# A change to a kernel

A Trainium2 kernel in raw Bass. Each change is traced through the code before it is run; then its result is given, and at the end why.

## The inputs

From the reference program:

~~~python
kernel_name = 'mk_macaron_d2_jaxref_r8_3f34ee'
~~~

The reference program's inputs, by name, type and shape:

~~~text
L0_attn_X: float32 [8, 256, 128]
L0_attn_Wq: float32 [128, 1024]
L0_attn_Wk: float32 [128, 256]
L0_attn_Wv: float32 [128, 256]
L0_attn_Wo: float32 [1024, 128]
L0_ffn_Wg: float32 [128, 8]
L0_ffn_bg: float32 [8]
L0_ffn_W0: float32 [8, 128, 512]
L0_ffn_b0: float32 [8, 512]
L0_ffn_W1: float32 [8, 128, 512]
L0_ffn_b1: float32 [8, 512]
L0_ffn_W2: float32 [8, 512, 128]
L0_ffn_b2: float32 [8, 128]
L1_attn_w: float32 [128]
L1_attn_u: float32 [128]
L1_attn_rk: float32 [128]
L1_attn_rv: float32 [128]
L1_attn_rr: float32 [128]
L1_attn_crk: float32 [128]
L1_attn_crr: float32 [128]
L1_attn_Wk: float32 [128, 128]
L1_attn_Wv: float32 [128, 128]
L1_attn_Wr: float32 [128, 128]
L1_attn_Wck: float32 [512, 128]
L1_attn_Wcv: float32 [128, 512]
L1_attn_Wcr: float32 [128, 128]
L1_attn_ln1_g: float32 [128]
L1_attn_ln1_b: float32 [128]
L1_attn_ln2_g: float32 [128]
L1_attn_ln2_b: float32 [128]
L1_ffn_W1: float32 [8, 128, 512]
L1_ffn_b1: float32 [8, 512]
L1_ffn_W2: float32 [8, 512, 128]
L1_ffn_b2: float32 [8, 128]
L1_ffn_gate_W: float32 [128, 8]
L1_ffn_shared_W: float32 [128, 128]
L1_ffn_shared_b: float32 [128]
L1_ffn_gamma: float32 [128]
L1_ffn_beta: float32 [128]
~~~

## The kernel

This version passes the check below. Parts that the changes do not touch are left out, as marked.

~~~python
import concourse.bass as bass
from concourse import mybir
from contextlib import ExitStack
F32 = mybir.dt.float32
R32 = mybir.dt.float32r
U32 = mybir.dt.uint32
I32 = mybir.dt.int32
ALU = mybir.AluOpType
ACT = mybir.ActivationFunctionType
AX = mybir.AxisListType
P = 128
B, T, D = 8, 256, 128
NT = B * T // P
NBLK = 4
TPB = NT // NBLK
BC = TPB * P
E = 8
HC = 4
EPS = 1e-5
TS = P
NTILE = (2 * NT * P + E * (TS - 1)) // TS
NA = -(-NTILE // 2) * 2
SLOTS_BASE = 2 * NT * P
WSLOTS, XSLOTS, PIECES, LAG = 4, 6, 4, 3
PACK = 8
WORDS = -(-NTILE // PACK)
BEHIND = 3
GLU_COLS = 3 * 512 + 2 * HC + 1
MLP_COLS = 2 * 512 + HC + 1
HD, KVH = 64, 4
QW, SINK, WK = 29, 4, 60
QB = -(-T // QW)
KEYS = SINK + WK
ROWS = 4 * QW
LEFT = WK - QW
XAW = LEFT + QB * QW
QPAD = QB * QW
PADS = 8
HIDDEN = -(2.0 ** 126)
ATTN_COLS = 1024 + 256 + 256 + 1024
QCOL, KCOL, VCOL, OCOL = 0, 1024, 1280, 1536
MASKED = -3.0e38
TINY = 1.1754943508222875e-38
KW, VW, RW, CKW, CRW, CVW, RWKV_COLS = 0, 128, 256, 384, 896, 1024, 1536
C_W, C_U, C_RK, C_RV, C_RR, C_CRK, C_CRR, C_G1, C_B1, C_G2, C_B2, N_COLS = range(12)
NEG_INF = -1e38
class Moe:
    def __init__(self, name, gated):
        self.name, self.gated = name, gated
        self.ups = 2 if gated else 1
        self.cols = GLU_COLS if gated else MLP_COLS
        self.bias_lin = self.ups * 512
        self.bias_act = self.bias_lin + HC * (self.ups - 1)
        self.bias_out = self.bias_act + HC
        self.down = self.bias_out + 1
        self.combine_scale = 0.5 if gated else 1.0
        self.func = ACT.Silu if gated else ACT.Gelu
def turns_of(slots, i):
    return len(range(i, NTILE, slots))
def signals_of_one_use(kind, what):
    if kind in ("glu", "mlp"):
        per = {"_up": HC * NTILE, "_act": HC * NTILE, "_hid": HC * NTILE, "_dn": HC * NTILE, "_gT": NTILE, "_xt": NTILE,
               "_yo": NTILE, "_xn_out": 16 * NBLK, "_logits": 1, "_scattered": 16 * NTILE, "_incl": 1, "_offs": 1,
               "_te": 1, "_weights_in": 16 * 3, "_tile_w": NTILE, "_tile_act": NTILE, "_diag": 1, "_rows": 1, "_out_bias": 2, "_onehot": PIECES, "_table": 1, "_idx": 1, "_gap": 1, "_tanh": 1}
        for i in range(XSLOTS):
            per[f"_xg_in{i}"] = 16 * turns_of(XSLOTS, i)
        for b in range(NBLK):
# ... lines 68 to 70 left out
OF_ONE_KIND = ("_act", "_tile_act", "_shared", "_shared_act", "_out_var", "_out_rstd")
class Stage:
    def __init__(self, kind, use, moe_use):
        self.kind, self.use, self.moe_use = kind, use, moe_use
    def shared(self, what):
        return self.kind in ("glu", "mlp") and what not in OF_ONE_KIND
    def __add__(self, what):
        return ("moe" if self.shared(what) else self.kind) + what
    def at(self, what, value):
        return value + (self.moe_use if self.shared(what) else self.use) * signals_of_one_use(self.kind, what)
def later(value):
    return not isinstance(value, int) or value > 0
def build_program(nc, x_in, glu_pack, glu_gate, glu_gate_b, mlp_pack, mlp_gate, mlp_shared, mlp_rows,
                  attn_pack, rwkv_pack, rwkv_cols, out, stages=("glu", "attn", "glu", "mlp", "rwkv", "mlp")):
    ctx = ExitStack()
    with ctx:
        def sb(name, shape, dt=F32):
            return ctx.enter_context(nc.sbuf_tensor(name, shape, dt))
        sems = {}
        def sem(name):
            if name not in sems:
                sems[name] = ctx.enter_context(nc.semaphore(name))
            return sems[name]
# ... lines 94 to 104 left out
        one_minus = sb("one_minus", [P, 5])
        half_u = sb("half_u", [P, 1])
        xn_tok = sb("xn_tok", [P, 2, TPB, D])
        xn_dram = nc.dram_tensor("xn_rows", [NT * P, D], F32)
        v_rows = nc.dram_tensor("v_rows", [2 * NBLK * 2 * XAW, 256], F32)
        y_dram = nc.dram_tensor("y_rows", [2 * NT * P, D], F32)
        banks = [ctx.enter_context(nc.psum_tensor(f"bank{i}", [P, 512], F32)) for i in range(8)]
        TRS = banks[6:8]
        TR = TRS[0]
        YD = [banks[4][:, 0:D], banks[5][:, 0:D]]
        XT = banks[6][:, 0:TS]
        BIAS = banks[2:4]
        OFFS, TOTS, TABLE = banks[4][:, 0:E], banks[4][:, E:2 * E], banks[4][:, 64:64 + NA]
        tri = sb("tri", [P, P])
        ones_sq = sb("ones_sq", [P, P])
        w8 = sb("w8", [P, E])
        not_first = sb("not_first", [P, E, NT])
        iota128 = sb("iota128", [P, P])
        tile_rows = sb("tile_rows", [P, NA])
        tile_at = sb("tile_at", [P, NTILE])
        code = sb("code", [P, 2 * NT])
        gate_raw = {"glu": sb("glu_gate_raw", [P, E]), "mlp": sb("mlp_gate_raw", [P, E])}
        gate_bias = sb("gate_bias", [P, E])
        shared_raw = sb("shared_raw", [P, D + 1])
        shared_row = sb("shared_row", [1, TPB * D])
# ... lines 130 to 141 left out
        upto = sb("upto", [P, E])
        te_cmp = sb("te_cmp", [1, NTILE, E])
        te_f = sb("te_f", [1, WORDS * PACK])
        te_word = sb("te_word", [1, WORDS], F32)
# ... lines 146 to 158 left out
        wo_raw = sb("wo_raw", [P, ATTN_COLS - OCOL])
        ah = sb("attn_hi", [P, OCOL], R32)
        al = sb("attn_lo", [P, OCOL], R32)
        row_at = sb("row_at", [P, 2])
        key_at = sb("key_at", [P, KEYS])
        seen = sb("seen", [P, 3, KEYS])
        def shared_place(*tensors):
            with ExitStack() as place:
                return [place.enter_context(nc.sbuf_tensor(n, s, d)) for n, s, d in tensors]
        eq_a, oh_a, oh_b, xm_tok, xT_sb, all_w, xg, xt, act_ring, hid, yo, y_in, sh_tok, mix_w, cv_w = shared_place(
            ("eq_a", [P, 2 * NT, NA], F32), ("oh_a", [P, 2 * NT, NA], R32), ("oh_b", [P, 2 * NT, P], R32),
            ("xm_tok", [P, NT, D], F32), ("xT_sb", [P, NBLK, BC], F32), ("all_w", [P, E * GLU_COLS], F32),
            ("xg", [P, XSLOTS, D], F32), ("xt", [P, 2, TS], F32), ("act_ring", [P, 4, TS], F32),
            ("hid", [P, 4, TS], F32), ("yo", [P, NTILE, D], F32),
            ("y_in", [P, 2, NT, D], F32), ("sh_tok", [P, NT, D], F32),
            ("mix_w", [P, 2, 1024], F32), ("cv_w", [P, 512], F32))
        xa_h, xa_l, kd, vd, q_sb, k_sb, v_sb, y_sb, scores, probs, probsT, rowmax, rowsum, rowinv, wo_T = shared_place(
            ("xa_hi", [P, BC], R32), ("xa_lo", [P, BC], R32),
            ("kd", [P, 2, 2, XAW], F32), ("vd", [P, 2, TPB, 2, 2, HD], F32),
            ("q_sb", [P, 2, 2 * QB, 2, 4, QW], F32), ("k_sb", [P, 2, 2 * QB, 2, 2, KEYS], F32),
            ("v_sb", [P, 2, 2, QB, 2, P], F32), ("y_sb", [P, 2, 8, QPAD], F32),
            ("scores", [P, 2, 8, KEYS], F32), ("probs", [P, 4, 8, KEYS], F32), ("probsT", [P, 2, 4 * ROWS], F32),
            ("rowmax", [P, 2, 8], F32), ("rowsum", [P, 2, 8], F32), ("rowinv", [P, 4, 8], F32), ("wo_T", [P, BC], F32))
        wt, = shared_place(("weights", [P, WSLOTS, 1024 + 2 * HC], F32))
        out_bias = y_in[:, 1, NT // 2:NT, :].rearrange("p t d -> p (t d)")
        diag = yo[:, NTILE - E:NTILE, :]
        zero_rows = y_in[:, 1, 0:2, :].rearrange("p t d -> p (t d)")
        attn_raw = y_in[:, 0, :, :].rearrange("p t d -> p (t d)")[:, 0:OCOL]
        rwkv_in = y_in[:, 0, :, :].rearrange("p t d -> p (t d)")[:, 0:RWKV_COLS]
        def overlapped(x):
            first = x[:, :, 0:WK]
            return bass.AP(first.tensor, first.offset, [list(first.ap[0]), list(first.ap[1]), [QW, QB], [1, WK]])
        (xa, xb_f, xin, kf, vf, rf, mm, t1, t2, ss, aa, qf, zf, relu, kc, sig, outs) = shared_place(
            ("xa", [P, 2, 2, T + 1], F32), ("xb", [P, 2, 2, T + 1], F32), ("xin", [P, NT, D], F32),
# ... lines 193 to 198 left out
        def prepared(n):
            return n > 0 and order[n][1] == "rwkv" and order[n - 1][1] == "mlp"
        def feeds(n):
            return n + 1 < len(order) and prepared(n + 1)
        def x_done(n):
            return sem("x_loaded") if n < 0 else sem(order[n][0] + "_x_done")
        def x_at(n, blocks):
            return 16 * NBLK if n < 0 else order[n][0].at("_x_done", blocks)
        chain = [0]
        def link(ins):
            chain[0] += 1
            ins.then_inc(sem("dve_chain"), 1)
            nc.vector.wait_ge(sem("dve_chain"), chain[0])
        block = ctx.enter_context(nc.Block())
        def rstd_pool(pool, st, name, n, slot=0):
            pool.wait_ge(sem(st + name + "_var"), st.at(name + "_var", n + 1))
            pool.tensor_tensor(rstd[:, slot, :], var_eps[:, slot, :], neghalf[:, :], ALU.pow).then_inc(
                sem(st + name + "_rstd"), 1)
        def three(pe, dst, w_h, w_l, v_h, v_l, start=True, stop=True):
            nc.tensor.matmul(dst, w_h, v_h, start=start, stop=False)
            nc.tensor.matmul(dst, w_h, v_l, start=False, stop=False)
            return nc.tensor.matmul(dst, w_l, v_h, start=False, stop=stop)
        def moments(v, st, name, src, slot=0):
            for t in range(TPB):
                ins = nc.vector.bn_stats(stats[:, slot, t, :], src(t))
            link(ins)
            for t in range(TPB):
                ins = nc.vector.bn_aggr(meanvar[:, slot, t, :], stats[:, slot, t, :])
            link(ins)
            nc.vector.tensor_scalar_add(var_eps[:, slot, :], meanvar[:, slot, :, 1], EPS).then_inc(
                sem(st + name + "_var"), 1)
        def normalise(v, st, name, src, n, slot=0, dst=None):
            v.wait_ge(sem(st + name + "_rstd"), st.at(name + "_rstd", n + 1))
            dst = dst or (lambda t: xn_tok[:, slot, t, :])
            for t in range(TPB):
                ins = nc.vector.tensor_scalar(dst(t), src(t), meanvar[:, slot, t, 0:1], rstd[:, slot, t:t + 1],
                                              ALU.subtract, ALU.mult)
            return ins
        def layernorm(v, st, name, src, n, dst=None):
            moments(v, st, name, src)
            return normalise(v, st, name, src, n, 0, dst)
        def all_weights(sp, n, st, m):
            pack = (glu_pack if m.gated else mlp_pack).rearrange("p (e c) -> p e c", e=E)
            here = all_w[:, 0:E * m.cols].rearrange("p (e c) -> p e c", e=E)
            up = m.ups * 512
            for first, there, count in ((up, up + 512, m.down - up), (0, 0, up), (m.down, up, 512)):
                sp.dma_start(here[:, :, first:first + count], pack[:, :, there:there + count]).then_inc(
                    sem(st + "_weights_in"), 16)
        def tile_words(eng, st, which=range(WORDS)):
            eng.wait_ge(sem(st + "_te"), st.at("_te", 1))
            return [eng.value_load(te_i[0:1, i:i + 1], min_val=0, max_val=E ** PACK - 1) for i in which]
        def expert(words, j):
            return (words[j // PACK] >> (3 * (j % PACK))) & (E - 1)
        def zero_values(sp):
            sp.wait_ge(sem("zero_rows_set"), 1)
            runs = 2 * NBLK * 2
            for first, count in ((0, LEFT), (LEFT + T, XAW - LEFT - T)):
                sp.dma_start(bass.AP(v_rows, first * 256, [[XAW * 256, runs], [256, count], [1, 256]]),
                             zero_rows[0:runs, :].unsqueeze(1).broadcast_to([runs, count, 256])).then_inc(
                    sem("v_zero"), 16)
        def moe_sp(sp, n, st, m):
# ... lines 260 to 266 left out
            if n == 0:
                zero_values(sp)
            sp.wait_ge(sem(st + "_scattered"), st.at("_scattered", 16 * NTILE))
            if n == 0:
                sp.wait_ge(sem("attn_w_ready"), 2 * OCOL // 512)
# ... lines 272 to 279 left out
        def gather(pool, n, st, m, j):
            slot = j % XSLOTS
            if j >= XSLOTS:
                pool.wait_ge(sem(st + "_gT"), st.at("_gT", j - XSLOTS + 1))
            pool.indirect_dma_start(
                out=xg[:, slot, :], out_offset=None, in_=xn_dram.ap()[:, :],
                in_offset=bass.IndirectOffsetOnAxis(ap=gidx[:, j:j + 1], axis=0)).then_inc(
                sem(st + f"_xg_in{slot}"), 16)
        def scatter(pool, n, st, m, j):
            pool.wait_ge(sem(st + "_yo"), st.at("_yo", j + 1))
            pool.indirect_dma_start(
                out=y_dram.ap()[:, :], out_offset=bass.IndirectOffsetOnAxis(ap=sidx[:, j:j + 1], axis=0),
                in_=yo[:, j, :], in_offset=None, bounds_check=SLOTS_BASE - 1, oob_is_err=False).then_inc(
                sem(st + "_scattered"), 16)
        def attn_weights(pool):
            pool.wait_ge(sem("attn_in"), 16)
            for c in range(OCOL // 512):
                cols = slice(c * 512, (c + 1) * 512)
                pool.tensor_tensor(ah[:, cols], attn_raw[:, cols], one[:, :].broadcast_to([P, 512]),
                                   ALU.mult).then_inc(sem("attn_w_ready"), 1)
                pool.wait_ge(sem("attn_w_ready"), 2 * c + 1)
                pool.tensor_tensor(al[:, cols], attn_raw[:, cols], ah[:, cols].bitcast(F32),
                                   ALU.subtract).then_inc(sem("attn_w_ready"), 1)
        def moe_pool(pool, n, st, m):
# ... lines 304 to 308 left out
            pool.wait_ge(sem(st + "_idx"), st.at("_idx", 1))
            for j in range(XSLOTS):
                gather(pool, n, st, m, j)
            for j in range(NTILE):
                if j + XSLOTS < NTILE:
                    gather(pool, n, st, m, j + XSLOTS)
                if j >= BEHIND:
                    scatter(pool, n, st, m, j - BEHIND)
            for j in range(NTILE - BEHIND, NTILE):
                scatter(pool, n, st, m, j)
            if not m.gated:
                for b in range(NBLK):
                    rstd_pool(pool, st, "_out", b, b % 2)
        def moe_act(act, n, st, m):
            def enter(b):
                act.wait_ge(sem(st + "_xT"), st.at("_xT", b + 1))
                act.activation(xT_sb[:, b, :], TRS[b % 2][:, :], ACT.Copy).then_inc(sem(st + "_xT_sb"), 1)
# ... lines 326 to 328 left out
            act.activation(tanh_gap[:, :], gap[:, :], ACT.Tanh, scale=0.5).then_inc(sem(st + "_tanh"), 1)
            if not m.gated:
                for b in range(NBLK):
                    act.wait_ge(sem(st + "_shared"), st.at("_shared", b + 1))
                    act.activation(sh_tok[:, TPB * b:TPB * (b + 1), :],
                                   banks[b][:, :].rearrange("p (t d) -> p t d", d=D), ACT.Gelu).then_inc(
                        sem(st + "_shared_act"), 1)
            def tile_in(j):
                act.wait_ge(sem(st + "_gT"), st.at("_gT", j + 1))
                if j >= 2:
                    act.wait_ge(sem(st + "_up"), st.at("_up", HC * (j - 1)))
                act.activation(xt[:, j % 2, :], XT, ACT.Copy).then_inc(sem(st + "_xt"), 1)
            def chunk(j, c):
                k = HC * j + c
                act.wait_ge(sem(st + "_up"), st.at("_up", k + 1))
                dst = act_ring if m.gated else hid
                if k >= 4:
                    if m.gated:
                        act.wait_ge(sem(st + "_hid"), st.at("_hid", k - 3))
                    else:
                        act.wait_ge(sem(st + "_dn"), st.at("_dn", k - 3))
                act.activation(dst[:, k % 4, :], banks[k % 4][:, 0:TS], m.func,
                               bias=wt[:, j % WSLOTS, m.bias_act + c:m.bias_act + c + 1]).then_inc(
                    sem(st + ("_act" if m.gated else "_hid")), 1)
            act.wait_ge(sem(st + "_rows"), st.at("_rows", 1))
            for i in range(2):
                act.activation(out_bias[:, 512 * i:512 * i + 512], BIAS[i][:, :], ACT.Copy).then_inc(
                    sem(st + "_out_bias"), 1)
            def tile_weights(j):
                if j >= WSLOTS:
                    act.wait_ge(sem(st + "_hid"), st.at("_hid", HC * (j - WSLOTS + 1)))
                act.activation(wt[:, j % WSLOTS, 0:512], all_w[:, bass.ds(expert(words, j) * m.cols, 512)],
                               ACT.Copy).then_inc(sem(st + "_tile_act"), 1)
            if m.gated:
                words = tile_words(act, st)
                act.wait_ge(sem(st + "_table"), st.at("_table", 1))
                act.wait_ge(sem(st + "_weights_in"), st.at("_weights_in", 16 * 3))
                for j in range(WSLOTS - 1):
                    tile_weights(j)
            tile_in(0)
            for j in range(NTILE):
                chunk(j, 0)
                chunk(j, 1)
                if j + 1 < NTILE:
                    tile_in(j + 1)
                chunk(j, 2)
                if m.gated and j + WSLOTS - 1 < NTILE:
                    tile_weights(j + WSLOTS - 1)
                chunk(j, 3)
        def moe_pe(pe, n, st, m):
            g = "glu" if m.gated else "mlp"
            def enter(b):
                pe.wait_ge(sem(st + "_in_norm"), st.at("_in_norm", b + 1))
                if b >= 2:
                    pe.wait_ge(sem(st + "_xT_sb"), st.at("_xT_sb", b - 1))
                for t in range(TPB):
                    ins = nc.tensor.transpose(TRS[b % 2][:, t * P:(t + 1) * P], xm_tok[:, TPB * b + t, :], ident[:, :])
                ins.then_inc(sem(st + "_xT"), 1)
            def gates(b):
                pe.wait_ge(sem(st + "_xT_sb"), st.at("_xT_sb", b + 1))
                for t in range(TPB):
                    at = (TPB * b + t) * E
                    ins = nc.tensor.matmul(banks[5][:, at:at + E], xT_sb[:, b, t * P:(t + 1) * P], gate_raw[g][:, :],
                                           start=True, stop=True)
                return ins
# ... lines 394 to 401 left out
            ins.then_inc(sem(st + "_logits"), 1)
            if not m.gated:
                for b in range(NBLK):
                    nc.tensor.matmul(banks[b][:, :], ones_sq[0:1, :], shared_row[0:1, :], start=True, stop=False)
                    for t in range(TPB):
                        ins = nc.tensor.matmul(banks[b][:, t * P:(t + 1) * P], xT_sb[:, b, t * P:(t + 1) * P],
                                               shared_raw[:, 0:D], start=False, stop=t == TPB - 1)
                    ins.then_inc(sem(st + "_shared"), 1)
            pe.wait_ge(sem(st + "_incl"), st.at("_incl", 1))
            nc.tensor.matmul(OFFS, tri[:, :], incl[:, :, NT - 1], start=True, stop=True)
            nc.tensor.matmul(TOTS, ones_sq[:, :], incl[:, :, NT - 1], start=True, stop=True).then_inc(
                sem(st + "_offs"), 1)
            words, first = tile_words(pe, st), [0, 0]
            for i in range(PIECES):
                pe.wait_ge(sem(st + "_onehot"), st.at("_onehot", i + 1))
                for q in range(2 * NT // PIECES):
                    u = 2 * NT // PIECES * i + q
                    ins = nc.tensor.matmul(TABLE, oh_b[:, u, :], oh_a[:, u, :], start=u == 0, stop=u == 2 * NT - 1)
            ins.then_inc(sem(st + "_table"), 1)
            pe.wait_ge(sem(st + "_diag"), st.at("_diag", 1))
            if not m.gated:
                pe.wait_ge(sem(st + "_shared_act"), st.at("_shared_act", NBLK))
            for i in range(2):
                ins = nc.tensor.matmul(BIAS[i][:, :], ones_sq[:, :],
                                       diag[:, 4 * i:4 * i + 4, :].rearrange("p e d -> p (e d)"), start=True, stop=True)
            ins.then_inc(sem(st + "_rows"), 1)
            def tile_in(j):
                slot = j % XSLOTS
                pe.wait_ge(sem(st + f"_xg_in{slot}"), st.at(f"_xg_in{slot}", 16 * (j // XSLOTS + 1)))
                if j:
                    pe.wait_ge(sem(st + "_xt"), st.at("_xt", j))
                nc.tensor.transpose(XT, xg[:, slot, :], ident[:, :]).then_inc(sem(st + "_gT"), 1)
            def up(j, c):
                k, slot = HC * j + c, j % WSLOTS
                if c == 0:
                    pe.wait_ge(sem(st + "_xt"), st.at("_xt", j + 1))
                    pe.wait_ge(sem(st + "_tile_w"), st.at("_tile_w", j + 1))
                    if m.gated:
                        pe.wait_ge(sem(st + "_tile_act"), st.at("_tile_act", j + 1))
                if k >= 4:
                    pe.wait_ge(sem(st + "_hid"), st.at("_hid", k - 3))
                elif not m.gated:
                    pe.wait_ge(sem(st + "_shared_act"), st.at("_shared_act", k + 1))
                if m.gated:
                    nc.tensor.matmul(banks[k % 4][:, TS:2 * TS], wt[:, slot, c * P:(c + 1) * P], xt[:, j % 2, :],
                                     start=True, stop=True)
                o = (m.ups - 1) * 512 + c * P
                nc.tensor.matmul(banks[k % 4][:, 0:TS], wt[:, slot, o:o + P], xt[:, j % 2, :],
                                 start=True, stop=True).then_inc(sem(st + "_up"), 1)
            def down(k):
                j, c = k // HC, k % HC
                pe.wait_ge(sem(st + "_hid"), st.at("_hid", k + 1))
                if c == 0 and j >= 2:
                    pe.wait_ge(sem(st + "_yo"), st.at("_yo", j - 1))
                if c == 0:
                    first[j % 2] = pe.snap(expert(words, j) * m.cols + m.down)
                nc.tensor.matmul(YD[j % 2], hid[:, k % 4, :], all_w[:, bass.ds(first[j % 2] + c * P, P)],
                                 start=c == 0, stop=c == HC - 1).then_inc(sem(st + "_dn"), 1)
            tile_in(0)
            for j in range(NTILE):
                for c in range(HC):
                    up(j, c)
                    k = HC * j + c - LAG
                    if k >= 0:
                        down(k)
                    if c == 1 and j + 1 < NTILE:
                        tile_in(j + 1)
            for k in range(HC * NTILE - LAG, HC * NTILE):
                down(k)
        def moe_dve(v, n, st, m):
            def tokens(b):
                return lambda t: x_tok[:, TPB * b + t, :]
            def enter_moments(b):
                v.wait_ge(x_done(n - 1), x_at(n - 1, b + 1))
                moments(v, st, "_in", tokens(b), b % 2)
            def enter_norm(b):
                normalise(v, st, "_in", tokens(b), b, b % 2, lambda t: xm_tok[:, TPB * b + t, :]).then_inc(
                    sem(st + "_in_norm"), 1)
# ... lines 480 to 485 left out
            def by_token(x):
                return x.unsqueeze(1).broadcast_to(wide)
            weights8 = w8[:, :].unsqueeze(2).broadcast_to(wide)
            v.wait_ge(sem(st + "_logits"), st.at("_logits", 1))
            lg = banks[5][:, 0:NT * E].rearrange("p (t e) -> p e t", e=E)
            if m.gated:
                link(nc.vector.tensor_tensor(logits[:, :, :], lg, gate_bias[:, :].unsqueeze(2).broadcast_to(wide),
                                             ALU.add))
# ... lines 494 to 536 left out
            link(nc.vector.tensor_scalar(pos_a[:, :], pos_i[:, :], -P, None, ALU.bitwise_and))
            per = 2 * NT // PIECES
            for i in range(PIECES):
                us = slice(i * per, (i + 1) * per)
                hi, lo = [P, per, NA], [P, per, P]
# ... lines 542 to 549 left out
            spread = [P, E, D]
            biases = all_w[:, 0:E * m.cols].rearrange("p (e c) -> p e c", e=E)[:, :, m.bias_out:m.bias_out + 1]
            nc.vector.tensor_tensor(diag, ident[:, :].unsqueeze(1).broadcast_to(spread), biases.broadcast_to(spread),
                                    ALU.mult).then_inc(sem(st + "_diag"), 1)
# ... lines 554 to 559 left out
            link(nc.vector.tensor_scalar(w_tok[:, 1, :], tanh_gap[:, :], -s, s, ALU.mult, ALU.add))
            if not m.gated:
                for b in range(NBLK):
                    tb = slice(TPB * b, TPB * (b + 1))
                    v.wait_ge(sem(st + "_shared_act"), st.at("_shared_act", b + 1))
                    nc.vector.tensor_scalar_mul(sh_tok[:, tb, :], sh_tok[:, tb, :], 0.5)
                    link(nc.vector.tensor_tensor(x_tok[:, tb, :], x_tok[:, tb, :],
                                                 half_beta[:, :].unsqueeze(1).broadcast_to([P, TPB, D]), ALU.add))
            def chunk(j, c):
                if not m.gated:
                    return
                k = HC * j + c
                v.wait_ge(sem(st + "_act"), st.at("_act", k + 1))
                if k >= 4:
                    v.wait_ge(sem(st + "_dn"), st.at("_dn", k - 3))
                nc.vector.scalar_tensor_tensor(
                    hid[:, k % 4, :], banks[k % 4][:, TS:2 * TS],
                    wt[:, j % WSLOTS, m.bias_lin + c:m.bias_lin + c + 1],
                    act_ring[:, k % 4, :], ALU.add, ALU.mult).then_inc(sem(st + "_hid"), 1)
            def tile_weights(j):
                slot = j % WSLOTS
                if j >= WSLOTS:
                    v.wait_ge(sem(st + "_hid"), st.at("_hid", HC * (j - WSLOTS + 1)))
                first = v.snap(expert(words, j) * m.cols)
                lo, hi = 512 * (m.ups - 1), m.bias_out
                nc.vector.tensor_copy(wt[:, slot, lo:hi], all_w[:, bass.ds(first + lo, hi - lo)]).then_inc(
                    sem(st + "_tile_w"), 1)
            def tile_out(j):
                v.wait_ge(sem(st + "_dn"), st.at("_dn", HC * (j + 1)))
                nc.vector.tensor_tensor(yo[:, j, :], YD[j % 2], out_bias[:, bass.ds(expert(words, j) * D, D)],
                                        ALU.add).then_inc(sem(st + "_yo"), 1)
            for j in range(WSLOTS - 1):
                tile_weights(j)
            words += tile_words(v, st, range(1, WORDS))
            v.wait_ge(sem(st + "_out_bias"), st.at("_out_bias", 2))
            for j in range(NTILE):
                for c in range(HC):
                    chunk(j, c)
                    if c == HC - 1 and j:
                        tile_out(j - 1)
                    if c == 0 and j + WSLOTS - 1 < NTILE:
                        tile_weights(j + WSLOTS - 1)
                if feeds(n) and 8 <= j < 8 + 11:
                    rwkv_weight(j - 8)
            tile_out(NTILE - 1)
            def mixed(b):
                v.wait_ge(sem(st + f"_y_in0{b}"), st.at(f"_y_in0{b}", 16))
                v.wait_ge(sem(st + f"_y_in1{b}"), st.at(f"_y_in1{b}", 16))
                for k in range(2):
                    for t in range(TPB * b, TPB * (b + 1)):
                        onto = x_tok if m.gated else sh_tok
                        ins = nc.vector.scalar_tensor_tensor(onto[:, t, :], y_in[:, k, t, :], w_tok[:, k, t:t + 1],
                                                             onto[:, t, :], ALU.mult, ALU.add)
                    if k == 0:
                        link(ins)
                return ins
            if m.gated:
                for b in range(NBLK):
                    mixed(b).then_inc(x_done(n), 1)
                return
            def out_moments(b):
                link(mixed(b))
                moments(v, st, "_out", lambda t: sh_tok[:, TPB * b + t, :], b % 2)
            def out_norm(b):
                tb = slice(TPB * b, TPB * (b + 1))
                spread = [P, TPB, D]
                link(normalise(v, st, "_out", lambda t: sh_tok[:, TPB * b + t, :], b, b % 2,
                               lambda t: sh_tok[:, TPB * b + t, :]))
                link(nc.vector.tensor_tensor(sh_tok[:, tb, :], sh_tok[:, tb, :],
                                             half_gamma[:, :].unsqueeze(1).broadcast_to(spread), ALU.mult))
                nc.vector.tensor_tensor(x_tok[:, tb, :], x_tok[:, tb, :], sh_tok[:, tb, :], ALU.add).then_inc(
                    x_done(n), 1)
# ... lines 632 to 636 left out
        def attn_items(i):
            return ((), (), ("V0", "V1"), ("K0", "K1"), ("Q0", "Q1"), ("Q2", "Q3"), ("Q4", "Q5"), ("Q6",), ("Q7",))
        ITEMS = [x for slot in attn_items(0) for x in slot]
        NI = len(ITEMS)
        def evacuated(number, by_dve):
            whole, rest = divmod(number, NI)
            mine = [x[0] == "K" if by_dve else x[0] != "K" for x in ITEMS]
            return whole * sum(mine) + sum(mine[:rest])
        PAIRS = NBLK * QB
        VG = 3
        def v_windows(i, s, h, first, count, width, step):
            at = ((h * NBLK + i) * 2 + s) * XAW + first
            return bass.AP(v_rows, at * 256, [[256, width], [step * 256, count], [1, 256]])
# ... lines 650 to 683 left out
            def normal(u):
                pool.wait_ge(sem(st + "_rowinv"), st.at("_rowinv", u + 1))
                pr = probs[0:ROWS, u % 4, :, :]
                pool.tensor_tensor(pr, pr, rowinv[0:ROWS, u % 4, :].unsqueeze(2).broadcast_to([ROWS, 8, KEYS]),
                                   ALU.mult).then_inc(sem(st + "_probs"), 1)
# ... lines 689 to 697 left out
            def enter(i):
                act.wait_ge(sem(st + "_xT"), st.at("_xT", i + 1))
                if i:
                    act.wait_ge(sem(st + "_proj"), st.at("_proj", NI * i))
                act.activation(xa_h[:, :], banks[7][:, :], ACT.Copy).then_inc(sem(st + "_xh"), 1)
# ... lines 703 to 723 left out
            def exponent(u):
                act.wait_ge(sem(st + "_centred"), st.at("_centred", u + 1))
                if u >= 4:
                    act.wait_ge(sem(st + "_probsT"), st.at("_probsT", u - 3))
                act.activation(probs[0:ROWS, u % 4, :, :], scores[0:ROWS, u % 2, :, :], ACT.Exp).then_inc(
                    sem(st + "_exp"), 1)
            def turned(u):
                act.wait_ge(sem(st + "_probsT"), st.at("_probsT", u + 1))
                if u >= 2:
                    act.wait_ge(sem(st + "_y"), st.at("_y", u - 1))
                act.activation(probsT[:, u % 2, :], banks[2 + u % 2][:, 0:4 * ROWS], ACT.Copy).then_inc(
                    sem(st + "_probsT_read"), 1)
            def mixed(u):
                i, q = u // QB, u % QB
                act.wait_ge(sem(st + "_y"), st.at("_y", u + 1))
                if q == 0 and i:
                    act.wait_ge(sem(st + "_wo_T"), st.at("_wo_T", i))
                act.activation(y_sb[:, :, :, q * QW:(q + 1) * QW].rearrange("p s j w -> p (s j) w"),
                               banks[4][:, 0:4 * ROWS].rearrange("p (g w) -> p g w", w=QW), ACT.Copy).then_inc(
                    sem(st + "_y_read"), 1)
            def leave(i):
                act.wait_ge(sem(st + "_wo_T"), st.at("_wo_T", i + 1))
                act.activation(wo_T[:, :], banks[7][:, :], ACT.Copy).then_inc(sem(st + "_wo_T_read"), 1)
# ... lines 747 to 886 left out
            def enter(i):
                v.wait_ge(x_done(n - 1), x_at(n - 1, i + 1))
                if i >= 2:
                    v.wait_ge(sem(st + "_xT"), st.at("_xT", i - 1))
                moments(v, st, "_in", lambda t: x_tok[:, TPB * i + t, :])
                normalise(v, st, "_in", lambda t: x_tok[:, TPB * i + t, :], i, 0,
                          lambda t: xn_tok[:, i % 2, t, :]).then_inc(sem(st + "_in_norm"), 1)
            def low(i):
                v.wait_ge(sem(st + "_xh"), st.at("_xh", i + 1))
                nc.vector.tensor_tensor(xa_l[:, :], banks[7][:, :], xa_h[:, :].bitcast(F32), ALU.subtract).then_inc(
                    sem(st + "_xl"), 1)
# ... lines 898 to 918 left out
            def clear_keys(par, h):
                nc.vector.memset(k_sb[HD * (1 - h):HD * (2 - h), par, :, :, h, :], 0.0).then_inc(sem(st + "_k_pad"), 1)
# ... lines 921 to 930 left out
            def sums(u):
                v.wait_ge(sem(st + "_exp"), st.at("_exp", u + 1))
                link(nc.vector.tensor_reduce(rowsum[0:ROWS, u % 2, :], probs[0:ROWS, u % 4, :, :], AX.X, ALU.add))
                link(nc.vector.tensor_scalar_max(rowsum[0:ROWS, u % 2, :], rowsum[0:ROWS, u % 2, :], TINY))
                if u >= 4:
                    v.wait_ge(sem(st + "_probs"), st.at("_probs", u - 3))
                nc.vector.reciprocal(rowinv[0:ROWS, u % 4, :], rowsum[0:ROWS, u % 2, :]).then_inc(sem(st + "_rowinv"), 1)
            def leave(i):
                v.wait_ge(sem(st + "_wo"), st.at("_wo", i + 1))
                xb = x_tok[:, TPB * i:TPB * (i + 1), :]
                nc.vector.tensor_tensor(xb, xb, banks[7][:, :].rearrange("p (t d) -> p t d", d=D),
                                        ALU.add).then_inc(x_done(n), 1)
# ... lines 943 to 972 left out
        def rwkv_raw(sp):
            sp.dma_start(rwkv_in, rwkv_pack).then_inc(sem("rwkv_in"), 16)
        def rwkv_weight(i):
            nc.vector.wait_ge(sem("rwkv_in"), 16)
            if i < 10:
                side, j = divmod(i, 5)
                lo, hi = ((KW, VW), (VW, RW), (RW, CKW), (CKW, CRW), (CRW, CVW))[j]
                scale = mix_cols[:, C_RK + j:C_RK + j + 1] if side == 0 else one_minus[:, j:j + 1]
                ins = nc.vector.tensor_scalar_mul(mix_w[:, side, lo:hi], rwkv_in[:, lo:hi], scale)
            else:
                ins = nc.vector.tensor_scalar_mul(cv_w[:, :], rwkv_in[:, CVW:RWKV_COLS], 0.5)
            ins.then_inc(sem("rwkv_w_ready"), 1)
        def rwkv_sp(sp, n, st, m):
            if not prepared(n):
                if n:
                    sp.wait_ge(x_done(n - 1), x_at(n - 1, NBLK))
                rwkv_raw(sp)
        def seqs(b):
            return slice(2 * b, 2 * b + 2)
        def two(ap):
            return ap.rearrange("p (s t) -> p s t", s=2)
# ... lines 994 to 996 left out
            def first_powers(b):
                pool.wait_ge(sem(st + "_in_var"), st.at("_in_var", b + 1))
                pool.tensor_tensor(rstd2[:, b % 2, :, :], var2[:, b % 2, :, :],
                                   neghalf[:, :].unsqueeze(1).broadcast_to([P, 2, TPB]), ALU.pow).then_inc(
                    sem(st + "_in_rstd"), 1)
            def residual(b):
                pool.wait_ge(sem(st + "_in_rstd"), st.at("_in_rstd", b + 1))
                for t in range(TPB):
                    ins = pool.tensor_scalar(xin[:, TPB * b + t, :], x_tok[:, TPB * b + t, :], meanvar[:, b % 2, t, 0:1],
                                             rstd2[:, b % 2, 0, t:t + 1], ALU.subtract, ALU.mult)
                ins.then_inc(sem(st + "_xin"), 1)
            def sum_and_difference(b):
                pool.wait_ge(sem(st + "_aa"), st.at("_aa", b + 1))
                pool.tensor_tensor(zf[:, seqs(b), :], vf[:, seqs(b), :], aa[:, seqs(b), 0:T], ALU.subtract)
                pool.tensor_tensor(vf[:, seqs(b), :], vf[:, seqs(b), :], aa[:, seqs(b), 0:T], ALU.add).then_inc(
                    sem(st + "_va"), 1)
            def second_power(b):
                rstd_pool(pool, st, "_ln2", b, 2)
            def outer_residual(b):
                pool.wait_ge(sem(st + "_x1"), st.at("_x1", b + 1))
                xb, x1 = x_tok[:, TPB * b:TPB * (b + 1), :], xin[:, TPB * b:TPB * (b + 1), :]
                pool.tensor_tensor(xb, xb, x1, ALU.add).then_inc(sem(st + "_x_x1"), 1)
# ... lines 1019 to 1030 left out
        def rwkv_act(act, n, st, m):
            def enter(b):
                act.wait_ge(sem(st + "_xaT"), st.at("_xaT", b + 1))
                if b >= 2:
                    act.wait_ge(sem(st + "_kvr"), st.at("_kvr", 3 * (b - 1)))
                act.activation(xa[:, b % 2, :, 1:T + 1], two(banks[6][:, :]), ACT.Identity, scale=mix_cols[:, C_G1:C_G1 + 1],
                               bias=mix_cols[:, C_B1:C_B1 + 1]).then_inc(sem(st + "_xa"), 1)
            def take(b, j):
                dst, scale = ((kf, 1.0), (vf, 0.25), (rf, 1.0))[j]
                act.wait_ge(sem(st + "_kvr"), st.at("_kvr", 3 * b + j + 1))
                act.activation(dst[:, seqs(b), :], two(banks[j][:, :]), ACT.Copy, scale=scale).then_inc(
                    sem(st + "_kvr_read"), 1)
            def decays(b, r):
                act.wait_ge(sem(st + "_clip"), st.at("_clip", CLIPS.index((b, r)) + 1))
                act.activation(t1[:, seqs(b), :], t1[:, seqs(b), :], ACT.Exp, scale=-1.0)
                act.activation(t2[:, seqs(b), :], t2[:, seqs(b), :], ACT.Exp).then_inc(sem(st + f"_decay{r}"), 1)
            def log_sum(b):
                act.wait_ge(sem(st + "_ss"), st.at("_ss", b + 1))
                act.activation(qf[:, seqs(b), :], ss[:, seqs(b), 0:T], ACT.Ln).then_inc(sem(st + "_ln_ss"), 1)
            def shares(b):
                act.wait_ge(sem(st + "_clip"), st.at("_clip", CLIPS.index((b, 1)) + 1))
                act.activation(qf[:, seqs(b), :], kf[:, seqs(b), :], ACT.Tanh, scale=0.5, bias=half_u[:, :]).then_inc(
                    sem(st + "_q"), 1)
            def gate(b):
                act.wait_ge(sem(st + "_kvr_read"), st.at("_kvr_read", 3 * b + 3))
                act.activation(rf[:, seqs(b), :], rf[:, seqs(b), :], ACT.Tanh, scale=0.5).then_inc(sem(st + "_gate"), 1)
            def second(b):
                act.wait_ge(sem(st + "_xbT"), st.at("_xbT", b + 1))
                if b >= 2:
                    act.wait_ge(sem(st + "_ck"), st.at("_ck", HC * (b - 1)))
                act.activation(xb_f[:, b % 2, :, 1:T + 1], two(banks[6][:, :]), ACT.Identity,
                               scale=mix_cols[:, C_G2:C_G2 + 1], bias=mix_cols[:, C_B2:C_B2 + 1]).then_inc(
                    sem(st + "_xb"), 1)
            def squares(b, c):
                k = HC * b + c
                act.wait_ge(sem(st + "_ck"), st.at("_ck", k + 1))
                act.activation(relu[:, k % 2, :], banks[3 + k % 2][:, :], ACT.Relu).then_inc(sem(st + "_relu"), 1)
                if k >= 4:
                    act.wait_ge(sem(st + "_cv"), st.at("_cv", k - 3))
                act.wait_ge(sem(st + "_relu"), st.at("_relu", k + 1))
                act.activation(kc[:, k % 4, :], relu[:, k % 2, :], ACT.Square).then_inc(sem(st + "_kc"), 1)
            def out_gate(b):
                act.wait_ge(sem(st + "_cr"), st.at("_cr", b + 1))
                if b >= 2:
                    act.wait_ge(sem(st + "_out"), st.at("_out", b - 1))
                act.activation(sig[:, b % 2, :], banks[2][:, :], ACT.Tanh, scale=0.5).then_inc(sem(st + "_sig"), 1)
# ... lines 1077 to 1136 left out
        def rwkv_pe(pe, n, st, m):
            def shifted(dst, cols, x):
                nc.tensor.matmul(dst, mix_w[:, 0, cols], x[:, :, 1:T + 1], start=True, stop=False)
                return nc.tensor.matmul(dst, mix_w[:, 1, cols], x[:, :, 0:T], start=False, stop=True)
            def turned(dst, src):
                for t in range(TPB):
                    ins = nc.tensor.transpose(dst[:, t * P:(t + 1) * P], src(t), ident[:, :])
                return ins
            def enter(b):
                pe.wait_ge(sem(st + "_ln1_norm"), st.at("_ln1_norm", b + 1))
                if b:
                    pe.wait_ge(sem(st + "_xa"), st.at("_xa", b))
                turned(banks[6], lambda t: xn_tok[:, 0, t, :]).then_inc(sem(st + "_xaT"), 1)
            def project(b, j):
                pe.wait_ge(sem(st + "_xa"), st.at("_xa", b + 1))
                if b:
                    pe.wait_ge(sem(st + "_kvr_read"), st.at("_kvr_read", 3 * (b - 1) + j + 1))
                c = (KW, VW, RW)[j]
                shifted(banks[j][:, :], slice(c, c + P), xa[:, b % 2, :, :]).then_inc(sem(st + "_kvr"), 1)
            def back(b):
                pe.wait_ge(sem(st + "_z"), st.at("_z", b + 1))
                if b:
                    pe.wait_ge(sem(st + "_x1"), st.at("_x1", b))
                turned(banks[7], lambda t: zf[:, 2 * b + t // 2, t % 2 * P:(t % 2 + 1) * P]).then_inc(
                    sem(st + "_zT"), 1)
            def second(b):
                pe.wait_ge(sem(st + "_ln2_norm"), st.at("_ln2_norm", b + 1))
                if b == 0:
                    pe.wait_ge(sem(st + "_xa"), st.at("_xa", NBLK))
                else:
                    pe.wait_ge(sem(st + "_xb"), st.at("_xb", b))
                turned(banks[6], lambda t: xn_tok[:, 1, t, :]).then_inc(sem(st + "_xbT"), 1)
            def up(b, c):
                k = HC * b + c
                pe.wait_ge(sem(st + "_xb"), st.at("_xb", b + 1))
                if k >= 2:
                    pe.wait_ge(sem(st + "_relu"), st.at("_relu", k - 1))
                shifted(banks[3 + k % 2][:, :], slice(CKW + c * P, CKW + (c + 1) * P), xb_f[:, b % 2, :, :]).then_inc(
                    sem(st + "_ck"), 1)
# ... lines 1176 to 1187 left out
            def down(b, c):
                k = HC * b + c
                pe.wait_ge(sem(st + "_kc"), st.at("_kc", k + 1))
                if c == 0 and b:
                    pe.wait_ge(sem(st + "_out"), st.at("_out", b))
                for t in range(TPB):
                    ins = nc.tensor.matmul(banks[5][:, t * P:(t + 1) * P], kc[:, k % 4, t * P:(t + 1) * P],
                                           cv_w[:, c * P:(c + 1) * P], start=c == 0 and t == 0,
                                           stop=c == HC - 1 and t == TPB - 1)
                ins.then_inc(sem(st + "_cv"), 1)
# ... lines 1198 to 1233 left out
        CLIPS = [(0, 0), (1, 0), (0, 1), (2, 0), (1, 1), (3, 0), (2, 1), (3, 1)]
        def rwkv_dve(v, n, st, m):
# ... lines 1236 to 1258 left out
            def clips(b):
                gap = kf[:, seqs(b), :]
                nc.vector.tensor_scalar_max(t1[:, seqs(b), :], gap, 0.0)
                nc.vector.tensor_scalar_min(t2[:, seqs(b), :], gap, 0.0).then_inc(sem(st + "_clip"), 1)
# ... lines 1263 to 1271 left out
            def sums(b):
                v.wait_ge(sem(st + "_decay0"), st.at("_decay0", b + 1))
                for s in range(2 * b, 2 * b + 2):
                    ins = nc.vector.tensor_tensor_scan(ss[:, s, 1:T + 1], t1[:, s, :], t2[:, s, :], 1.0, ALU.mult, ALU.add)
                ins.then_inc(sem(st + "_ss"), 1)
            def gaps(b):
                v.wait_ge(sem(st + "_ln_ss"), st.at("_ln_ss", b + 1))
                link(nc.vector.tensor_tensor(kf[:, seqs(b), :], kf[:, seqs(b), :], qf[:, seqs(b), :], ALU.subtract))
                clips(b)
            def mixes(b):
                v.wait_ge(sem(st + "_decay1"), st.at("_decay1", b + 1))
                v.wait_ge(sem(st + "_kvr_read"), st.at("_kvr_read", 3 * b + 2))
                link(nc.vector.tensor_tensor(t2[:, seqs(b), :], t2[:, seqs(b), :], vf[:, seqs(b), :], ALU.mult))
                for s in range(2 * b, 2 * b + 2):
                    ins = nc.vector.tensor_tensor_scan(aa[:, s, 1:T + 1], t1[:, s, :], t2[:, s, :], 0.0, ALU.mult, ALU.add)
                ins.then_inc(sem(st + "_aa"), 1)
            def gated(b):
                z = zf[:, seqs(b), :]
                v.wait_ge(sem(st + "_q"), st.at("_q", b + 1))
                v.wait_ge(sem(st + "_va"), st.at("_va", b + 1))
                link(nc.vector.tensor_tensor(z, z, qf[:, seqs(b), :], ALU.mult))
                link(nc.vector.tensor_tensor(z, z, vf[:, seqs(b), :], ALU.add))
                v.wait_ge(sem(st + "_gate"), st.at("_gate", b + 1))
                nc.vector.scalar_tensor_tensor(z, rf[:, seqs(b), :], 1.0, z, ALU.add, ALU.mult).then_inc(sem(st + "_z"), 1)
            def first_sum(b):
                v.wait_ge(sem(st + "_zT"), st.at("_zT", b + 1))
                v.wait_ge(sem(st + "_xin"), st.at("_xin", b + 1))
                x1 = xin[:, TPB * b:TPB * (b + 1), :]
                nc.vector.tensor_tensor(x1, x1, banks[7][:, :].rearrange("p (t d) -> p t d", d=D), ALU.add).then_inc(
                    sem(st + "_x1"), 1)
                v.wait_ge(sem(st + "_x1"), st.at("_x1", b + 1))
                moments(v, st, "_ln2", lambda t: xin[:, TPB * b + t, :], 2)
            def second_norm(b):
                if b:
                    v.wait_ge(sem(st + "_xbT"), st.at("_xbT", b))
                normalise(v, st, "_ln2", lambda t: xin[:, TPB * b + t, :], b, 2,
                          lambda t: xn_tok[:, 1, t, :]).then_inc(sem(st + "_ln2_norm"), 1)
            def leave(b):
                v.wait_ge(sem(st + "_cv"), st.at("_cv", HC * (b + 1)))
                v.wait_ge(sem(st + "_sig"), st.at("_sig", b + 1))
                nc.vector.scalar_tensor_tensor(outs[:, b % 2, :], sig[:, b % 2, :], 1.0, banks[5][:, :], ALU.add,
# ... lines 1313 to 1361 left out
        GLU, MLP = Moe("glu", True), Moe("mlp", False)
# ... lines 1363 to 1423 left out
        def _(act):
            for n, (st, kind) in enumerate(order):
                parts[kind][3](act, n, st, parts[kind][0])
        @block.tensor
        def _(pe):
            pe.wait_ge(sem("ident_set"), 1)
            for n, (st, kind) in enumerate(order):
                parts[kind][4](pe, n, st, parts[kind][0])
# ... lines 1432 to 1468 left out
    def a(name):
        return np.ascontiguousarray(np.asarray(i[name]))
    def col(v):
        return v.reshape(-1, 128).T
    def pack(ups, down, biases):
        per = []
        for e in range(E):
            down_e = down[e].reshape(HC, 128, 128).transpose(1, 0, 2).reshape(128, 512)
            per.append(np.concatenate([u[e] for u in ups] + [down_e] + [col(b[e]) for b in biases], axis=1))
        return np.ascontiguousarray(np.concatenate(per, axis=1))
# ... lines 1479 to 1495 left out
def kernel(**inputs):
    import concourse.bacc as bacc
    from concourse.bass_utils import run_bass_kernel_spmd
    nc = bacc.Bacc("TRN2", target_bir_lowering=False, num_devices=1)
    arrays = _layout(inputs)
    args = [nc.dram_tensor(n, x.shape, mybir.dt.from_np(x.dtype), kind="ExternalInput").ap()
            for n, x in arrays.items()]
    args.append(nc.dram_tensor("out", (B, T, D), F32, kind="ExternalOutput").ap())
    build_program(nc, *args)
    return run_bass_kernel_spmd(nc, [arrays], core_ids=[0]).results[0]["out"]
~~~

## The check

Each version is built for the chip and then run in the instruction-level simulator with its race detector on. The run must end, and the outputs must be finite and agree with the reference within bounds. A version can fail by a data race, a semaphore race, a deadlock, NaN or inf, wrong values, a read of memory that it has not written, or a refusal by the build. The simulator fills memory that was never written with NaN and refuses most reads of bytes that still belong to an earlier tile.

## Change 1, to the kernel above

~~~diff
--- before.py
+++ after.py
@@ -21,7 +21,8 @@
 NTILE = (2 * NT * P + E * (TS - 1)) // TS
 NA = -(-NTILE // 2) * 2
 SLOTS_BASE = 2 * NT * P
-WSLOTS, XSLOTS, PIECES, LAG = 4, 6, 4, 3
+WSLOTS, XSLOTS, PIECES, LAG = 4, 6, 4, 4
+UPS, RING = 5, 8
 PACK = 8
 WORDS = -(-NTILE // PACK)
 BEHIND = 3
@@ -114,6 +115,8 @@
         YD = [banks[4][:, 0:D], banks[5][:, 0:D]]
         XT = banks[6][:, 0:TS]
         BIAS = banks[2:4]
+        def up_place(k, half):
+            return (*banks[0:4], banks[7])[k % UPS][:, half * TS:(half + 1) * TS]
         OFFS, TOTS, TABLE = banks[4][:, 0:E], banks[4][:, E:2 * E], banks[4][:, 64:64 + NA]
         tri = sb("tri", [P, P])
         ones_sq = sb("ones_sq", [P, P])
@@ -168,8 +171,8 @@
         eq_a, oh_a, oh_b, xm_tok, xT_sb, all_w, xg, xt, act_ring, hid, yo, y_in, sh_tok, mix_w, cv_w = shared_place(
             ("eq_a", [P, 2 * NT, NA], F32), ("oh_a", [P, 2 * NT, NA], R32), ("oh_b", [P, 2 * NT, P], R32),
             ("xm_tok", [P, NT, D], F32), ("xT_sb", [P, NBLK, BC], F32), ("all_w", [P, E * GLU_COLS], F32),
-            ("xg", [P, XSLOTS, D], F32), ("xt", [P, 2, TS], F32), ("act_ring", [P, 4, TS], F32),
-            ("hid", [P, 4, TS], F32), ("yo", [P, NTILE, D], F32),
+            ("xg", [P, XSLOTS, D], F32), ("xt", [P, 2, TS], F32), ("act_ring", [P, RING, TS], F32),
+            ("hid", [P, RING, TS], F32), ("yo", [P, NTILE, D], F32),
             ("y_in", [P, 2, NT, D], F32), ("sh_tok", [P, NT, D], F32),
             ("mix_w", [P, 2, 1024], F32), ("cv_w", [P, 512], F32))
         xa_h, xa_l, kd, vd, q_sb, k_sb, v_sb, y_sb, scores, probs, probsT, rowmax, rowsum, rowinv, wo_T = shared_place(
@@ -342,12 +345,12 @@
                 k = HC * j + c
                 act.wait_ge(sem(st + "_up"), st.at("_up", k + 1))
                 dst = act_ring if m.gated else hid
-                if k >= 4:
+                if k >= RING:
                     if m.gated:
-                        act.wait_ge(sem(st + "_hid"), st.at("_hid", k - 3))
+                        act.wait_ge(sem(st + "_hid"), st.at("_hid", k - RING + 1))
                     else:
-                        act.wait_ge(sem(st + "_dn"), st.at("_dn", k - 3))
-                act.activation(dst[:, k % 4, :], banks[k % 4][:, 0:TS], m.func,
+                        act.wait_ge(sem(st + "_dn"), st.at("_dn", k - RING + 1))
+                act.activation(dst[:, k % RING, :], up_place(k, 0), m.func,
                                bias=wt[:, j % WSLOTS, m.bias_act + c:m.bias_act + c + 1]).then_inc(
                     sem(st + ("_act" if m.gated else "_hid")), 1)
             act.wait_ge(sem(st + "_rows"), st.at("_rows", 1))
@@ -368,9 +371,9 @@
             tile_in(0)
             for j in range(NTILE):
                 chunk(j, 0)
-                chunk(j, 1)
                 if j + 1 < NTILE:
                     tile_in(j + 1)
+                chunk(j, 1)
                 chunk(j, 2)
                 if m.gated and j + WSLOTS - 1 < NTILE:
                     tile_weights(j + WSLOTS - 1)
@@ -438,15 +441,15 @@
                     pe.wait_ge(sem(st + "_tile_w"), st.at("_tile_w", j + 1))
                     if m.gated:
                         pe.wait_ge(sem(st + "_tile_act"), st.at("_tile_act", j + 1))
-                if k >= 4:
-                    pe.wait_ge(sem(st + "_hid"), st.at("_hid", k - 3))
-                elif not m.gated:
+                if k >= UPS:
+                    pe.wait_ge(sem(st + "_hid"), st.at("_hid", k - UPS + 1))
+                elif not m.gated and k < 4:
                     pe.wait_ge(sem(st + "_shared_act"), st.at("_shared_act", k + 1))
                 if m.gated:
-                    nc.tensor.matmul(banks[k % 4][:, TS:2 * TS], wt[:, slot, c * P:(c + 1) * P], xt[:, j % 2, :],
+                    nc.tensor.matmul(up_place(k, 1), wt[:, slot, c * P:(c + 1) * P], xt[:, j % 2, :],
                                      start=True, stop=True)
                 o = (m.ups - 1) * 512 + c * P
-                nc.tensor.matmul(banks[k % 4][:, 0:TS], wt[:, slot, o:o + P], xt[:, j % 2, :],
+                nc.tensor.matmul(up_place(k, 0), wt[:, slot, o:o + P], xt[:, j % 2, :],
                                  start=True, stop=True).then_inc(sem(st + "_up"), 1)
             def down(k):
                 j, c = k // HC, k % HC
@@ -455,7 +458,7 @@
                     pe.wait_ge(sem(st + "_yo"), st.at("_yo", j - 1))
                 if c == 0:
                     first[j % 2] = pe.snap(expert(words, j) * m.cols + m.down)
-                nc.tensor.matmul(YD[j % 2], hid[:, k % 4, :], all_w[:, bass.ds(first[j % 2] + c * P, P)],
+                nc.tensor.matmul(YD[j % 2], hid[:, k % RING, :], all_w[:, bass.ds(first[j % 2] + c * P, P)],
                                  start=c == 0, stop=c == HC - 1).then_inc(sem(st + "_dn"), 1)
             tile_in(0)
             for j in range(NTILE):
@@ -464,7 +467,7 @@
                     k = HC * j + c - LAG
                     if k >= 0:
                         down(k)
-                    if c == 1 and j + 1 < NTILE:
+                    if c == 0 and j + 1 < NTILE:
                         tile_in(j + 1)
             for k in range(HC * NTILE - LAG, HC * NTILE):
                 down(k)
@@ -570,12 +573,12 @@
                     return
                 k = HC * j + c
                 v.wait_ge(sem(st + "_act"), st.at("_act", k + 1))
-                if k >= 4:
-                    v.wait_ge(sem(st + "_dn"), st.at("_dn", k - 3))
+                if k >= RING:
+                    v.wait_ge(sem(st + "_dn"), st.at("_dn", k - RING + 1))
                 nc.vector.scalar_tensor_tensor(
-                    hid[:, k % 4, :], banks[k % 4][:, TS:2 * TS],
+                    hid[:, k % RING, :], up_place(k, 1),
                     wt[:, j % WSLOTS, m.bias_lin + c:m.bias_lin + c + 1],
-                    act_ring[:, k % 4, :], ALU.add, ALU.mult).then_inc(sem(st + "_hid"), 1)
+                    act_ring[:, k % RING, :], ALU.add, ALU.mult).then_inc(sem(st + "_hid"), 1)
             def tile_weights(j):
                 slot = j % WSLOTS
                 if j >= WSLOTS:
@@ -595,12 +598,13 @@
             for j in range(NTILE):
                 for c in range(HC):
                     chunk(j, c)
-                    if c == HC - 1 and j:
-                        tile_out(j - 1)
+                    if c == 1 and j >= 2:
+                        tile_out(j - 2)
                     if c == 0 and j + WSLOTS - 1 < NTILE:
                         tile_weights(j + WSLOTS - 1)
                 if feeds(n) and 8 <= j < 8 + 11:
                     rwkv_weight(j - 8)
+            tile_out(NTILE - 2)
             tile_out(NTILE - 1)
             def mixed(b):
                 v.wait_ge(sem(st + f"_y_in0{b}"), st.at(f"_y_in0{b}", 16))
~~~

### Trace

1. Hunks in order.
 - Constants: `LAG` 3 to 4; new `UPS = 5`, `RING = 8`.
 - `up_place(k, half)`: banks 0-3 and 7, columns 0:128 or 128:256.
 - `act_ring` and `hid` grow from 4 to 8 entries.
 - ACT `chunk`: ring index `k % RING`, waits `k - RING + 1`, reads `up_place(k, 0)`.
 - ACT loop: `tile_in(j + 1)` now precedes `chunk(j, 1)`.
 - PE `up`: `_hid` wait `k - UPS + 1`, shared wait only for `k < 4`, new destinations.
 - PE `down`: reads `hid[:, k % RING, :]`; PE `tile_in(j + 1)` follows c == 0.
 - DVE `chunk`: `_dn` wait `k - RING + 1`, new ring and bank.
 - DVE `tile_out(j - 2)` after c == 1, plus two calls at the tail.

2. Sizes. NT = 16, NTILE = (4096 + 1016) // 128 = 39, NA = 40, and k runs 0..155.

3. Up banks. k = 0..4 use banks 0, 1, 2, 3, 7; k = 5 uses bank 0 again. It waits `_hid >= 1`, so chunk 0 is finished. k = 80 (bank 0) waits `_hid >= 76`, which covers chunk 75. k = 155 waits 151, which covers chunk 150. For glu, `_hid` comes from DVE, which had waited `_act`, so both the ACT read of half 0 and the DVE read of half 1 are over. For mlp, ACT itself raises `_hid` and is the only reader. The wait covers the whole bank, so no PE write meets a reader in it.

4. Does bank 7 still hold something live at k = 4, which carries no `_hid` or shared wait? `TRS = banks[6:8]`, so `enter(1)` and `enter(3)` transpose into bank 7 and ACT copies it out, raising `_xT_sb`. PE's `gates(b)` waits `_xT_sb >= b + 1`. Its calls are left out, but `_logits` follows them and the routing needs all four blocks. The mlp shared matmuls read `xT_sb[:, b, ...]` for every b too. So PE passes `_xT_sb = 4` before `up(1, 0)`. Closed by the wait in `gates`.

5. Banks 0-3 at the loop's start. mlp has already waited `_shared_act >= NBLK` before `BIAS`. `BIAS` fills banks 2 and 3; ACT copies them to `out_bias` before its `tile_in(0)`, and `up(0, 0)` waits `_xt >= 1`. ACT is strict FIFO, so that later increment covers both copies.

6. Bank 7 leaving the stage. The next users (attn `enter`, moe `enter(1)`) wait `_in_norm`, which DVE raises after its last `mixed`; DVE had waited `_dn >= 156` in `tile_out(38)`, and `down(155)` had waited `_hid >= 156`. rwkv's `back` waits `_z`, later still. All bank 7 readers are done.

7. Ring `hid`. Chunk 8 writes entry 0 after `_dn >= 1`, so `down(0)` has read it. Chunk 80 waits 73, whose last is `down(72)`, entry 0. Chunk 155 waits 148, so `down(147)`, entry 3, is done. Right for DVE (glu) and ACT (mlp). Ring `act_ring`: ACT at k = 8 waits `_hid >= 1`, so DVE has read entry 0.

8. Output banks. PE in tile j runs up(j,0), down(4j-4), tile_in(j+1), up(j,1), down(4j-3), and so on. So `down` for tile j-1 falls wholly in iteration j. `down` of tile j with c == 0 waits `_yo >= j - 1`, which is `tile_out(j - 2)`, the last reader of `YD[j % 2]`. While DVE reads bank 4 for tile j-2, PE may only write bank 5 for tile j-1. `first[j % 2]` is set anew at each c == 0, with one tile live at a time.

9. Could the later `tile_out` deadlock? Take j = 2. PE: up(2,0) k = 8 needs `_hid` 4; down(4) needs `_hid` 5 and, being tile 1, no `_yo`. DVE: chunk(2,1) needs `_act` 10, so up 9, which PE reaches; then `tile_out(0)` needs `_dn` 4, raised in iteration 1. At j = 3, down(8) needs `_yo` 1, given after chunk(2,1). Middle, j = 20: down(76) needs `_yo >= 18`, i.e. `tile_out(17)`, done after chunk(19,1), whose up 77 came an iteration earlier. Every edge points backward.

10. Tail. The loop gives `tile_out(0..36)`, then 37 and 38: 39 increments, matching `"_yo": NTILE`. PE's tail down(152) needs `_yo >= 37`, given by `tile_out(36)` after chunk(38,1). `tile_out(37)` needs `_dn` 152, raised in iteration 38. No cycle.

11. `tile_in` order. PE raises `_gT = j + 2` after up(j,0) and down(4j-4), neither of which needs anything ACT issues after `tile_in(j + 1)`: down(4j-4) needs `_hid` 4j-3, from chunk(j-1,0). ACT's `tile_in(j + 1)` waits `_up >= 4j`, so tile j-1's reads of `xt[(j+1) % 2]` are over. PE's transpose into `XT` waits `_xt >= j + 1`, so ACT has emptied bank 6.

12. `wt` slots. `tile_weights(j + 3)` reuses tile j-1's slot after `_hid >= 4j`, on ACT and DVE. That implies up, act and hid of tile j-1, and so all readers. The running-ahead of PE by one more chunk does not alter this.

13. Pool. At j it does gather(j+6), waiting `_gT >= j+1`, then scatter(j-3), waiting `_yo >= j-2`. `tile_out(j-3)` comes after chunk(j-1,1), and PE needs only gathers already issued up to tile j+6. No loop.

14. Space and aliasing. The moe place ended at 155424 bytes and gains 4096, giving 159520; the attn place sums to 159104, so the peak rises 416 bytes. The resident total cannot be formed, as declarations are left out. `yo` moves to 104736..124704, `y_in` to 124704..141088, `mix_w` to 149280..157472 and `cv_w` to 159520. New overlaps are the tail of `yo` with `y_sb`, the end of `out_bias` with `scores` (140800..141088), and `wo_T` with `mix_w` and `cv_w`, counting the attn place alone. In n = 2, `diag` and `out_bias` are written after DVE passed attn `leave`, which waits `_wo`, after all reads of `scores`, `v_sb` and `y_sb`. `mix_w` is written only in the mlp two stages after attn. The rwkv place is partly left out; its printed tensors, estimated from how they are indexed, end near 119 KB, below `y_in`.

15. Weighing. Operands keep their engines and dtypes; each up matmul is start and stop in one, so the shared bank's flags do not matter. No fault was found. The riskiest new access is the PE write to bank 7 at k = 4, closed by `pe.wait_ge(sem(st + "_xT_sb"), st.at("_xT_sb", b + 1))`. What remains open is the 416-byte growth and unseen lines. The forecast is that the version passes.

Verdict before the run: it passes the check (chance of passing: 90 in 100).

### Result

The version passed the check. It also gave the right result on a Trainium2 chip.

## Why change 1 passed

A near version failed with a data race:

~~~text
PsumBankConflict: PSUM bank conflict (core 0): PE WRITE(bank0) and the earlier DVE READ(bank0) both use PSUM bank 0, partitions 0-31, and nothing orders them: the earlier instruction is DVE instruction #141 and engine PE is only synchronized with DVE instructions through #139.
[cut]
~~~

From that version to this one:

~~~diff
--- before.py
+++ after.py
@@ -22,6 +22,6 @@
 NA = -(-NTILE // 2) * 2
 SLOTS_BASE = 2 * NT * P
-WSLOTS, XSLOTS, PIECES, LAG = 4, 6, 4, 6
-RING = 8
+WSLOTS, XSLOTS, PIECES, LAG = 4, 6, 4, 4
+UPS, RING = 5, 8
 PACK = 8
 WORDS = -(-NTILE // PACK)
@@ -117,6 +117,5 @@
         BIAS = banks[2:4]
         def up_place(k, half):
-            at = (k // 4 % 2 * 2 + half) * TS
-            return banks[k % 4][:, at:at + TS]
+            return (*banks[0:4], banks[7])[k % UPS][:, half * TS:(half + 1) * TS]
         OFFS, TOTS, TABLE = banks[4][:, 0:E], banks[4][:, E:2 * E], banks[4][:, 64:64 + NA]
         tri = sb("tri", [P, P])
@@ -443,6 +442,8 @@
                     if m.gated:
                         pe.wait_ge(sem(st + "_tile_act"), st.at("_tile_act", j + 1))
-                if k >= RING:
-                    pe.wait_ge(sem(st + "_hid"), st.at("_hid", k - RING + 1))
+                if k >= UPS:
+                    pe.wait_ge(sem(st + "_hid"), st.at("_hid", k - UPS + 1))
+                elif not m.gated and k < 4:
+                    pe.wait_ge(sem(st + "_shared_act"), st.at("_shared_act", k + 1))
                 if m.gated:
                     nc.tensor.matmul(up_place(k, 1), wt[:, slot, c * P:(c + 1) * P], xt[:, j % 2, :],
~~~

The easiest place to break is a PE write into an up bank whose previous chunk is still being read. `up_place` picks `(*banks[0:4], banks[7])[k % UPS]`, so a bank returns after 5 chunks. From k = 5, `pe.wait_ge(sem(st + "_hid"), st.at("_hid", k - UPS + 1))` requires chunk k - 5 to be finished. In the gated stage, DVE raises `_hid` after waiting `_act`, so both readers are done.

The near version put two chunks in one bank, at different columns: `(k // 4 % 2 * 2 + half) * TS` in `banks[k % 4]`. Its wait began only at `k >= RING` and covered chunk k - 8, the previous user of those columns, leaving chunk k - 4 in the same bank unordered. The message shows that: a PE write and a DVE read of bank 0, with PE synchronized through #139 while the read is #141. The pair is likely an up matmul and the DVE `chunk` four earlier.

The deciding rule, that PSUM is guarded by bank × quadrant and not by address, comes from the skill page on PSUM and agrees with the message. The kernel before the change kept it with `banks[k % 4]` and a wait of `k - 3`. Bank 7's first use, k = 4, follows the `_xT_sb` waits in `gates`.

The trace in hindsight. The forecast was right. Step 3 decided it, with step 4 for bank 7.

Step 14 is false in "New overlaps are the tail of `yo` with `y_sb`, the end of `out_bias` with `scores` (140800..141088), and `wo_T` with `mix_w` and `cv_w`". `rowmax`, `rowsum` and `rowinv` (156800..157056) also newly meet `mix_w` (149280..157472), which ended at 153376 before. The step's reason covers them: `mix_w` is written two stages after attn. Its other totals recount correctly.

Steps 4 and 14 rested partly on left-out lines: the calls of `gates`, the resident total and the rwkv shapes. The result settles that the 416-byte growth fits. The tile, ring and `_yo` counts in steps 7 to 10 recount correctly.

To carry over. When a change lets PE run further ahead through PSUM, check that the wait before each write covers the last readers of the whole bank in those quadrants, not only of the columns written; and when a bank joins the rotation, check its earlier users.
